# GNN layer kernel: finer table stores, carry-row setup moved ahead of the round loop, and a rescheduled layer-norm tail

A Trainium2 kernel in raw Bass, reviewed for correctness before it was run.

## The reference

~~~python
import numpy as np
import jax
import jax.numpy as jnp
def _softmax(x, axis=-1):
    return jax.nn.softmax(x, axis=axis)
def _gelu(x):
    return jax.nn.gelu(x, approximate=True)
def _silu(x):
    return jax.nn.silu(x)
def _sigmoid(x):
    return jax.nn.sigmoid(x)
def _layernorm(x, axis=-1, eps=1e-05):
    m = jnp.mean(x, axis=axis, keepdims=True)
    v = jnp.var(x, axis=axis, keepdims=True)
    return (x - m) / jnp.sqrt(v + eps)
def _scatter_add(tgt, idx, src, axis=0):
    return tgt.at[idx].add(src)
def _segment_sum(src, seg, n):
    return jax.ops.segment_sum(src, seg, n)
kernel_name = 'mk_gnn_resnorm_d1_gnn_r8_a1ea8f'
def setup_inputs(seed: int=0):
    np.random.seed(seed)
    _w = jnp.asarray
    def _rec_inputs():
        import jax
        import jax.numpy as jnp
        _gk = jax.random.key(seed)
        x = -0.0003713 + 1 * jax.random.normal(jax.random.fold_in(_gk, 1), (6250, 256), jnp.float32)
        src = jax.random.randint(jax.random.fold_in(_gk, 2), (100000,), 0, 6250, jnp.int32)
        dst = jnp.minimum((6250 * jax.random.uniform(jax.random.fold_in(_gk, 3), (100000,)) ** 2.0).astype(jnp.int32), 49999)
        _o = jnp.argsort(dst, stable=True)
        src = src[_o]
        dst = dst[_o]
        return (x, src, dst)
    x, src, dst = _rec_inputs()
    def _L0_gnn_setup():
        import jax, jax.numpy as jnp
        import numpy as np
        N_NODES = 6250
        N_EDGES = 100000
        D_IN = 256
        D_HID = 256
        D_OUT = 256
        key = jax.random.key(seed)
        k_x, k_e, k_w1, k_wm = jax.random.split(key, 4)
        input_matrix = jax.random.normal(k_x, (N_NODES, D_IN), dtype=jnp.float32)
        adjacency_coo_matrix = jax.random.randint(k_e, (2, N_EDGES), 0, N_NODES, dtype=jnp.int32)
        fc_w = jax.random.normal(k_w1, (D_IN, D_HID), dtype=jnp.float32) * (1.0 / np.sqrt(D_IN))
        fc_b = jnp.zeros((D_HID,), dtype=jnp.float32)
        lim = np.sqrt(6.0 / (D_IN + D_HID + D_OUT)).astype(np.float32)
        weights_matrix = jax.random.uniform(k_wm, (D_IN + D_HID, D_OUT), dtype=jnp.float32, minval=-lim, maxval=lim)
        return {'input_matrix': input_matrix, 'adjacency_coo_matrix': adjacency_coo_matrix, 'fc_w': fc_w, 'fc_b': fc_b, 'weights_matrix': weights_matrix}
    _L0_gnn_all = _L0_gnn_setup()
    _L0_gnn_in = {k: v for k, v in _L0_gnn_all.items() if k in ('fc_w', 'fc_b', 'weights_matrix')}
    del _L0_gnn_all
    return {'x': x, 'src': src, 'dst': dst, 'L0_gnn_fc_w': _L0_gnn_in['fc_w'], 'L0_gnn_fc_b': _L0_gnn_in['fc_b'], 'L0_gnn_weights_matrix': _L0_gnn_in['weights_matrix']}
def reference(x, src, dst, L0_gnn_fc_w, L0_gnn_fc_b, L0_gnn_weights_matrix):
    import jax
    import jax.numpy as jnp
    def _L0_gnn_ref(input_matrix, adjacency_coo_matrix, fc_w, fc_b, weights_matrix):
        import jax, jax.numpy as jnp
        import numpy as np
        N_NODES = 6250
        N_EDGES = 100000
        D_IN = 256
        D_HID = 256
        D_OUT = 256
        n_nodes = input_matrix.shape[0]
        edge_src = adjacency_coo_matrix[0]
        edge_trg = adjacency_coo_matrix[1]
        neighbors = input_matrix[edge_trg]
        neighbors_repr = jax.nn.relu(neighbors @ fc_w + fc_b)
        aggregated = jax.ops.segment_max(neighbors_repr, edge_src, num_segments=n_nodes)
        aggregated = jnp.maximum(aggregated, 0.0)
        concat = jnp.concatenate([input_matrix, aggregated], axis=1)
        return concat @ weights_matrix
    edge_index = jnp.stack([src, dst])
    x = _layernorm(x + _L0_gnn_ref(x, edge_index, L0_gnn_fc_w, L0_gnn_fc_b, L0_gnn_weights_matrix), axis=-1)
    return x
_drawn_inputs = setup_inputs
def setup_inputs(seed=0):
    import zlib
    import numpy as np
    out = dict(_drawn_inputs(seed))
    spreads = {'L0_gnn_fc_b': (0.0, 0.1)}
    factors = {}
    for name, (base, spread) in spreads.items():
        noise = np.random.default_rng([zlib.crc32(name.encode()), seed]).standard_normal(out[name].shape)
        drawn = base * np.exp(spread * noise) if base else spread * noise
        out[name] = jnp.asarray(drawn.astype(out[name].dtype))
    for name, factor in factors.items():
        out[name] = (out[name] * factor).astype(out[name].dtype)
    return out
~~~

## The kernel before

This version passed the check below.

~~~python
from contextlib import ExitStack
import concourse.bass as bass
from concourse import mybir
ALU = mybir.AluOpType
ACT = mybir.ActivationFunctionType
F32 = mybir.dt.float32
BF16 = mybir.dt.bfloat16
I32 = mybir.dt.int32
P = 128
D = 256
DC = D // P
NODES = 6250
NP = 125
NT = NODES // NP
SPREAD = 112
EDGES = 100000
EC = EDGES // NP
LOGW = 10
W = 1 << LOGW
LOGN = LOGW + 7
HALF = W // 2
DST_BITS = 13
MARK = 0x20000000
PAD_KEY = float(2.0 ** 127)
SEG0 = MARK >> DST_BITS
LEAD = 64
ROUNDS = -(-EDGES // P)
HR = 17
BODIES = ROUNDS // (2 * HR)
GATHER_GROUPS = [range(0, 4), range(4, 8), range(8, 12), range(12, 15), range(15, HR)]
STORE_PARTS = [(0, 12), (12, HR)]
FIX0 = P * ROUNDS
ZERO_ROW = FIX0 + P
TABLE = ZERO_ROW + 1
ROUNDER = float(3 << 22)
HG = 5
GROUPS = NT // HG
LOOPED = 4
NORM_LAG = 8
EPS = 1e-5
C_ID, C_TRI, C_IOTA, C_SIGN, C_ROW, C_ONE = 0, P, 2 * P, 3 * P, 3 * P + 8, 4 * P
C_ALL = 5 * P
def build(nc, x, src, dst, fc_w, fc_b, wm, consts, out):
    assert NP * NT == NODES and NP * EC == EDGES and 2 * HR * BODIES == ROUNDS and EC <= W
    ctx = ExitStack()
    with ctx:
        def sb(name, shape, dt):
            return ctx.enter_context(nc.sbuf_tensor(name, shape, dt))
        def ps(name, shape):
            return ctx.enter_context(nc.psum_tensor(name, shape, F32))
        def sem(name):
            return ctx.enter_context(nc.semaphore(name))
        keys_dram = nc.dram_tensor("sorted_keys", [LEAD + P * W], F32).ap()
        h_dram = nc.dram_tensor("h_rows", [NODES, D], F32).ap()
        table = nc.dram_tensor("running_max", [TABLE, D], F32).ap()
        table_rounds = table[0:FIX0, :].rearrange("(p c) f -> p c f", c=ROUNDS)
        base = sb("base", [P, NT * D], F32)
        cst = sb("cst", [P, C_ALL], F32)
        w_cat = sb("w_cat", [P, DC, 2 * D], F32)
        w2 = sb("w2", [P, DC, D], F32)
        bias = sb("bias", [1, D], F32)
        xt = sb("xt", [P, 2, DC, P], F32)
        ring = sb("ring", [P, 2 * HR, D], F32)
        runmax = sb("runmax", [P, 2 * HR, D], F32)
        srt = sb("srt", [P, ROUNDS + 1], F32)
        seg = sb("seg", [P, ROUNDS + 1], I32)
        nbr = sb("nbr", [P, ROUNDS], I32)
        same = sb("same", [P, ROUNDS], F32)
        node_p = sb("node_p", [P, ROUNDS], BF16)
        node_i = sb("node_i", [P, ROUNDS], BF16)
        nbr_now = sb("nbr_now", [P, 2, HR], I32)
        same_now = sb("same_now", [P, 2, HR], F32)
        iota = sb("iota", [P, P], BF16)
        hot_p = sb("hot_p", [P, 2, HR, P], BF16)
        hot_i = sb("hot_i", [P, 2, HR, NT], BF16)
        col = sb("col", [P, 16], F32)
        first_at = sb("first_at", [P, 1], I32)
        node_at = sb("node_at", [P, NT], I32)
        stats = sb("stats", [P, 2, HG, 6], F32)
        mv = sb("mv", [P, 2, HG, 2], F32)
        std = sb("std", [P, NT], F32)
        rstd = sb("rstd", [P, NT], F32)
        shift = sb("shift", [P, NT], F32)
        eps = sb("eps", [P, 1], F32)
        flat = ring[:, :, :].rearrange("p a b -> p (a b)")
        keys = [flat[:, 0:W], flat[:, W:2 * W]]
        signed = flat[:, 2 * W:3 * W]
        upper = flat[:, 3 * W:3 * W + HALF]
        src_in = flat[:, 4 * W:4 * W + EC].bitcast(I32)
        dst_in = flat[:, 5 * W:5 * W + EC].bitcast(I32)
        key_bits = keys[1].bitcast(I32)
        flat_max = runmax[:, :, :].rearrange("p a b -> p (a b)")
        node_f = flat_max[:, 20 * D:20 * D + ROUNDS]
        node_t = flat_max[:, 24 * D:24 * D + ROUNDS]
        xg = [runmax[:, s * HG:(s + 1) * HG, :] for s in range(2)]
        hg = [runmax[:, (2 + s) * HG:(3 + s) * HG, :] for s in range(2)]
        first_rows = ring[:, 20, :]
        fix_rows = ring[:, 21, :]
        carry_t = flat[:, 22 * D:22 * D + 2 * (P + 1)].rearrange("p (c n) -> p c n", c=2)
        w_row = flat[:, 25 * D:25 * D + P]
        w_diag = flat[:, 26 * D:26 * D + P]
        cnt, incl, last, first, e_p, s_p, t_a, t_b = (
            flat[:, 27 * D + n * 64:27 * D + n * 64 + NT] for n in range(8))
        agg = [ring[:, s * HG:(s + 1) * HG, :] for s in range(2)]
        tp = ps("tp", [P, W])
        bp = ps("bp", [P, W])
        xt_ps = ps("xt_ps", [P, 2, 512])
        mm_ps = ps("mm_ps", [P, 2, 512])
        cnt_ps = tp[:, 0:NT]
        off_ps = tp[:, HALF:HALF + 1]
        z_ps = bp[:, 0:D]
        wrow_ps = bp[:, HALF:HALF + P]
        carry_ps = xt_ps[:, 0, 0:D]
        ident = cst[:, C_ID:C_ID + P]
        tri = cst[:, C_TRI:C_TRI + P]
        ones = cst[:, C_ONE:C_ONE + P]
        L_FIRST, CONT, WHOLE, CARRY_ON, OFF = range(5)
        s_edges = sem("edges_loaded")
        s_consts = sem("consts_loaded")
        s_weights = sem("weights_loaded")
        s_x = [sem(f"x_loaded_{s}") for s in range(2)]
        s_wcat = sem("w_cat_ready")
        s_xt_t = sem("x_transposed")
        s_xt_c = sem("xt_copied")
        s_mm = sem("h_product_done")
        s_h = sem("h_evacuated")
        s_h_st = [sem(f"h_stored_{s}") for s in range(2)]
        s_sort = sem("sort_steps")
        s_signed = sem("signed_pieces")
        s_tr = sem("sort_transposes")
        s_up = sem("upper_copied")
        s_keys_st = sem("keys_stored")
        s_lead = sem("lead_stored")
        s_srt = sem("sorted_loaded")
        s_dec = sem("decoded")
        s_pre = sem("vector_setup")
        s_staged = sem("halves_staged")
        s_pool = sem("pool_halves")
        s_rows = [[sem(f"rows_{h}_{g}") for g in range(len(GATHER_GROUPS))] for h in range(2)]
        s_acc = sem("rounds_done")
        s_tab = [sem(f"table_stored_{h}") for h in range(2)]
        s_hot = sem("onehots_ready")
        s_hot_free = sem("onehots_free")
        s_cnt = sem("count_steps")
        s_off = sem("offsets_ready")
        s_first = sem("first_rows_loaded")
        s_zt = sem("carry_transposes")
        s_fix = sem("fix_steps")
        s_fix_st = sem("fix_rows_stored")
        s_agg = [sem(f"agg_loaded_{j}") for j in range(2 * HG)]
        s_at = sem("agg_transposed")
        s_at_c = sem("agg_copied")
        s_y = sem("agg_product_done")
        s_sum = sem("y_summed")
        s_stat = sem("statistics_ready")
        s_seen = sem("statistics_seen")
        s_var = sem("variance_ready")
        s_std = sem("deviation_ready")
        s_rstd = sem("rstd_ready")
        s_scale = sem("scales_ready")
        s_norm = sem("tiles_normed")
        s_out = sem("out_stored")
        PARTS = (slice(0, SPREAD), slice(SPREAD, NP))
        x_tiles = x.rearrange("(p i) f -> p i f", i=NT)
        h_tiles = h_dram.rearrange("(p i) f -> p i f", i=NT)
        out_rows = out.rearrange("(p i) f -> p (i f)", i=NT)
        SETUP = 4
        IN_PART = LOGW * (LOGW + 1) // 2
        level_end = {LOGW: SETUP + IN_PART}
        for k in range(LOGW + 1, LOGN + 1):
            level_end[k] = level_end[k - 1] + k + 1
        SORTED = level_end[LOGN]
        held = {LOGW: IN_PART % 2}
        for k in range(LOGW + 1, LOGN + 1):
            held[k] = (held[k - 1] + k) % 2
        def turned_end(k):
            return level_end[k - 1] + (k - LOGW) + 1
        def turned_held(k):
            return (held[k - 1] + k - LOGW) % 2
        state = runmax[:, 2 * HR - 1, :]
        zeros_p, zeros_i = hot_p[:, 0, 0, :], hot_i[:, 0, 0, :]
        FIX_DONE = 6
        CNT_DONE = 19
        DECODED = 17
        block = ctx.enter_context(nc.Block())
        @block.sync
        def _(sp):
            sp.dma_start(src_in[0:NP, :], src.rearrange("(p c) -> p c", c=EC)).then_inc(s_edges, 16)
            sp.dma_start(dst_in[0:NP, :], dst.rearrange("(p c) -> p c", c=EC)).then_inc(s_edges, 16)
            sp.dma_start(cst[:, :], consts).then_inc(s_consts, 16)
            def load_x(g):
                for part in PARTS:
                    sp.dma_start(xg[g % 2][part, :, :], x_tiles[part, g * HG:(g + 1) * HG, :]).then_inc(s_x[g % 2], 16)
            load_x(0)
            sp.dma_start(w_cat[:, :, 0:D], fc_w.rearrange("(c p) n -> p c n", c=DC)).then_inc(s_weights, 16)
            sp.dma_start(w_cat[:, :, D:2 * D], wm[0:D, :].rearrange("(c p) n -> p c n", c=DC)).then_inc(s_weights, 16)
            sp.dma_start(w2[:, :, :], wm[D:2 * D, :].rearrange("(c p) n -> p c n", c=DC)).then_inc(s_weights, 16)
            sp.dma_start(bias[:, :], fc_b.rearrange("(a n) -> a n", a=1)).then_inc(s_weights, 16)
            load_x(1)
            sp.wait_ge(s_consts, 16)
            sp.dma_start(keys_dram[LEAD - 1:LEAD].rearrange("(a n) -> a n", a=1),
                         cst[0:1, C_IOTA:C_IOTA + 1]).then_inc(s_lead, 16)
            sp.wait_ge(s_acc, 1)
            for h in range(2):
                sp.dma_start(table[ZERO_ROW:ZERO_ROW + 1, h * P:(h + 1) * P], state[0:1, h * P:(h + 1) * P]).then_inc(s_tab[h], 16)
            for g in range(GROUPS):
                sp.wait_ge(s_h, 2 + HG * (g + 1))
                for part in PARTS:
                    sp.dma_start(h_tiles[part, g * HG:(g + 1) * HG, :], hg[g % 2][part, :, :]).then_inc(s_h_st[g % 2], 16)
                if g + 2 < GROUPS:
                    sp.wait_ge(s_xt_t, HG * (g + 1))
                    load_x(g + 2)
            sp.wait_ge(s_sort, SORTED)
            sp.dma_start(keys_dram[LEAD:LEAD + P * W].rearrange("(p c) -> p c", c=W), keys[held[LOGN]]).then_inc(s_keys_st, 16)
            sp.wait_ge(s_keys_st, 16)
            sp.wait_ge(s_lead, 16)
            chunks = keys_dram[LEAD - 1:LEAD - 1 + P * ROUNDS].rearrange("(p c) -> p c", c=ROUNDS)
            sp.dma_start(srt[:, 0:ROUNDS], chunks).then_inc(s_srt, 16)
            ends = keys_dram[LEAD - 1 + ROUNDS:LEAD - 1 + ROUNDS + P * ROUNDS].rearrange("(p c) -> p c", c=ROUNDS)
            sp.dma_start(srt[:, ROUNDS:ROUNDS + 1], ends[:, 0:1], allow_slow_non_contiguous=True).then_inc(s_srt, 16)
            with sp.Fori(0, BODIES) as i:
                for h in range(2):
                    for a, e in STORE_PARTS:
                        sp.wait_ge(s_acc, 1 + 2 * HR * i + HR * h + e)
                        sp.dma_start(table_rounds[:, bass.ds(2 * HR * i + HR * h + a, e - a), :],
                                     runmax[:, h * HR + a:h * HR + e, :]).then_inc(s_tab[h], 16)
            sp.wait_ge(s_fix, FIX_DONE)
            sp.dma_start(table[FIX0:FIX0 + P, :], fix_rows).then_inc(s_fix_st, 16)
            with sp.Fori(0, GROUPS) as g:
                sp.wait_ge(s_norm, g * HG + HG)
                for part in PARTS:
                    sp.dma_start(out_rows[part, bass.ds(g * HG * D, HG * D)],
                                 base[part, bass.ds(g * HG * D, HG * D)]).then_inc(s_out, 16)
            sp.wait_ge(s_out, 32 * GROUPS)
            for s in range(2):
                sp.wait_ge(s_h_st[s], 32 * (GROUPS // 2))
        @block.gpsimd
        def _(pool):
            pool.wait_ge(s_consts, 16)
            pool.wait_ge(s_weights, 64)
            for c in range(DC):
                diag = w_cat[:, c, D + c * P:D + (c + 1) * P]
                pool.tensor_tensor(diag, diag, ident, ALU.add)
            pool.tensor_copy(iota[:, :], cst[:, C_IOTA:C_IOTA + P])
            pool.memset(eps[:, :], EPS).then_inc(s_wcat, 1)
            for s in range(2):
                pool.wait_ge(s_h_st[s], 32 * (GROUPS // 2))
            with pool.Fori(0, BODIES) as i:
                for h in range(2):
                    pool.wait_ge(s_staged, 2 * i + h + 1)
                    pool.sem_inc(s_pool, 1)
                    for g, rounds in enumerate(GATHER_GROUPS):
                        for r in rounds:
                            pool.indirect_dma_start(
                                ring[:, h * HR + r, :], None, h_dram,
                                bass.IndirectOffsetOnAxis(ap=nbr_now[:, h, r:r + 1], axis=0)).then_inc(s_rows[h][g], 16)
            for h in range(2):
                pool.wait_ge(s_tab[h], 16 + 32 * BODIES)
            pool.indirect_dma_start(first_rows, None, table[0:FIX0, :],
                                    bass.IndirectOffsetOnAxis(ap=first_at[:, :], axis=0)).then_inc(s_first, 16)
            pool.wait_ge(s_cnt, CNT_DONE)
            pool.wait_ge(s_fix_st, 16)
            for t in range(NT):
                if t >= 2 * HG:
                    pool.wait_ge(s_at, t - 2 * HG + 1)
                pool.indirect_dma_start(agg[t // HG % 2][:, t % HG, :], None, table,
                                        bass.IndirectOffsetOnAxis(ap=node_at[:, t:t + 1], axis=0)).then_inc(s_agg[t % (2 * HG)], 16)
        def h_products(pe, g, s):
            def turn(j):
                slot = (s * HG + j) % 2
                if j == 0:
                    pe.wait_ge(s_x[s], 16 * (g - s) + 32)
                pe.wait_ge(s_xt_c, g * HG + j + 1)
                for c in range(DC):
                    ins = pe.transpose(xt_ps[:, slot, c * P:c * P + NP], xg[s][0:NP, j, c * P:(c + 1) * P],
                                       ident[0:NP, 0:NP])
                ins.then_inc(s_xt_t, 1)
            def product(j):
                slot = (s * HG + j) % 2
                pe.wait_ge(s_xt_c, g * HG + j + 3)
                pe.wait_ge(s_h, g * HG + j + 1)
                for c in range(DC):
                    pe.matmul(mm_ps[0:NP, slot, :], xt[:, slot, c, 0:NP], w_cat[:, c, :], start=(c == 0), stop=False,
                              skip_group_check=True)
                pe.matmul(mm_ps[0:NP, slot, 0:D], ones[0:1, 0:NP], bias[0:1, :], start=False, stop=True,
                          skip_group_check=True).then_inc(s_mm, 1)
            turn(0)
            for j in range(HG):
                if j + 1 < HG:
                    turn(j + 1)
                product(j)
        def copy_turned(act, turned, copied, n, slot):
            act.wait_ge(turned, n + 1)
            act.copy(xt[:, slot, :, 0:NP],
                     xt_ps[:, slot, 0:D].rearrange("p (c n) -> p c n", c=DC)[:, :, 0:NP]).then_inc(copied, 1)
        def h_evacuate(act, g, s):
            copy_turned(act, s_xt_t, s_xt_c, g * HG, s * HG % 2)
            for j in range(HG):
                slot = (s * HG + j) % 2
                if j + 1 < HG:
                    copy_turned(act, s_xt_t, s_xt_c, g * HG + j + 1, 1 - slot)
                act.wait_ge(s_mm, g * HG + j + 1)
                if j == 0 and not (isinstance(g, int) and g < 2):
                    act.wait_ge(s_h_st[s], 16 * (g - s))
                act.activation(hg[s][0:NP, j, :], mm_ps[0:NP, slot, 0:D], ACT.Relu)
                act.copy(base[0:NP, bass.ds((g * HG + j) * D, D)], mm_ps[0:NP, slot, D:2 * D]).then_inc(s_h, 1)
        def level_base(k, per_level):
            return per_level * (k - LOGW - 1)
        def pairs(buf, d):
            v = buf.rearrange("p (a two d) -> p a two d", two=2, d=d)
            return v[:, :, 0, :], v[:, :, 1, :]
        @block.tensor
        def _(pe):
            pe.wait_ge(s_wcat, 1)
            for s in range(2):
                h_products(pe, s, s)
            with pe.Fori(1, LOOPED // 2) as b:
                for s in range(2):
                    h_products(pe, 2 * b + s, s)
            for k in range(LOGW + 1, LOGN + 1):
                for b in range(W // P):
                    if b % 2 == 0:
                        pe.wait_ge(s_signed, level_base(k, 4) + b // 2 + 1)
                    ins = pe.transpose(tp[:, b * P:(b + 1) * P], signed[:, b * P:(b + 1) * P], ident)
                    if b % 4 == 3:
                        ins.then_inc(s_tr, 1)
                pe.wait_ge(s_sort, turned_end(k))
                for b in (4, 5, 6, 7, 0, 1, 2, 3):
                    ins = pe.transpose(bp[:, b * P:(b + 1) * P], keys[turned_held(k)][:, b * P:(b + 1) * P], ident)
                    if b % 4 == 3:
                        ins.then_inc(s_tr, 1)
                g = LOOPED + k - LOGW - 1
                if g < GROUPS:
                    h_products(pe, g, g % 2)
            pe.wait_ge(s_dec, DECODED)
            pe.matmul(cnt_ps, zeros_p, zeros_i, start=True, stop=False, skip_group_check=True).then_inc(s_hot_free, 2)
            with pe.Fori(0, BODIES) as i:
                for h in range(2):
                    pe.wait_ge(s_hot, 2 * i + h + 1)
                    for r in range(HR):
                        ins = pe.matmul(cnt_ps, hot_p[:, h, r, :], hot_i[:, h, r, :], start=False, stop=False,
                                        skip_group_check=True)
                    ins.then_inc(s_hot_free, 1)
            pe.wait_ge(s_fix, 1)
            pe.matmul(wrow_ps, ones, w_diag, start=True, stop=True).then_inc(s_zt, 1)
            pe.wait_ge(s_acc, 1 + ROUNDS)
            for c in range(DC):
                ins = pe.transpose(z_ps[:, c * P:(c + 1) * P], state[:, c * P:(c + 1) * P], ident)
            ins.then_inc(s_zt, 1)
            pe.wait_ge(s_fix, 5)
            for c in range(DC):
                ins = pe.transpose(carry_ps[:, c * P:(c + 1) * P], carry_t[:, c, 0:P], ident)
            ins.then_inc(s_zt, 1)
            pe.wait_ge(s_cnt, 2)
            pe.matmul(off_ps, tri, incl[:, NT - 1:NT], start=True, stop=True).then_inc(s_off, 1)
            def turn(g, s, j):
                slot = (s * HG + j) % 2
                pe.wait_ge(s_agg[s * HG + j], 8 * (g - s) + 16)
                pe.wait_ge(s_at_c, g * HG + j + 1)
                for c in range(DC):
                    ins = pe.transpose(xt_ps[:, slot, c * P:(c + 1) * P], agg[s][:, j, c * P:(c + 1) * P], ident)
                ins.then_inc(s_at, 1)
            def product(g, s, j):
                slot = (s * HG + j) % 2
                pe.wait_ge(s_at_c, g * HG + j + 3)
                pe.wait_ge(s_sum, g * HG + j + 1)
                for c in range(DC):
                    ins = pe.matmul(mm_ps[0:NP, slot, 0:D], xt[:, slot, c, 0:NP], w2[:, c, :],
                                    start=(c == 0), stop=(c == DC - 1))
                ins.then_inc(s_y, 1)
            pe.wait_ge(s_fix, FIX_DONE)
            with pe.Fori(0, GROUPS // 2) as b:
                for s in range(2):
                    g = 2 * b + s
                    turn(g, s, 0)
                    for j in range(HG):
                        if j + 1 < HG:
                            turn(g, s, j + 1)
                        product(g, s, j)
        @block.scalar
        def _(act):
            act.sem_inc(s_xt_c, 2)
            act.sem_inc(s_h, 2)
            act.sem_inc(s_at_c, 2)
            for s in range(2):
                h_evacuate(act, s, s)
            with act.Fori(1, LOOPED // 2) as b:
                for s in range(2):
                    h_evacuate(act, 2 * b + s, s)
            for k in range(LOGW + 1, LOGN + 1):
                act.wait_ge(s_sort, level_end[k - 1])
                for q in range(4):
                    cols = slice(q * W // 4, (q + 1) * W // 4)
                    act.mul(signed[:, cols], keys[held[k - 1]][:, cols],
                            cst[:, C_SIGN + k - LOGW:C_SIGN + k - LOGW + 1]).then_inc(s_signed, 1)
                for h in range(2):
                    act.wait_ge(s_tr, level_base(k, 4) + h + 1)
                    act.copy(upper[:, h * HALF // 2:(h + 1) * HALF // 2].rearrange("p (a d) -> p a d", d=1 << (k - LOGW - 1)),
                             pairs(tp[:, h * HALF:(h + 1) * HALF], 1 << (k - LOGW - 1))[1]).then_inc(s_up, 1)
                act.wait_ge(s_tr, level_base(k, 4) + 3)
                act.copy(upper, bp[:, HALF:W]).then_inc(s_up, 1)
                g = LOOPED + k - LOGW - 1
                if g < GROUPS:
                    h_evacuate(act, g, g % 2)
            def stage(h, t):
                act.copy(nbr_now[:, h, :], nbr[:, bass.ds(t, HR)])
                act.copy(same_now[:, h, :], same[:, bass.ds(t, HR)]).then_inc(s_staged, 1)
            act.wait_ge(s_dec, 5)
            for h in range(2):
                stage(h, h * HR)
            with act.Fori(0, BODIES - 1) as i:
                for h in range(2):
                    act.wait_ge(s_acc, 1 + 2 * HR * i + (h + 1) * HR)
                    stage(h, 2 * HR * (i + 1) + h * HR)
            def deviation(g, s):
                act.wait_ge(s_var, g + 1)
                act.activation(std[0:NP, bass.ds(g * HG, HG)], mv[0:NP, s, :, 1], ACT.Sqrt,
                               bias=eps[0:NP, :]).then_inc(s_std, 1)
            def normalise(n, scaled=None):
                if scaled is not None:
                    act.wait_ge(s_scale, scaled)
                y = base[0:NP, bass.ds(n * D, D)]
                act.activation(y, y, ACT.Identity, bias=shift[0:NP, bass.ds(n, 1)],
                               scale=rstd[0:NP, bass.ds(n, 1)]).then_inc(s_norm, 1)
            def tail_group(g, s, warm):
                for j in range(HG):
                    copy_turned(act, s_at, s_at_c, g * HG + j, (s * HG + j) % 2)
                    if j == 1 and warm > 0:
                        deviation(g - 1, 1 - s)
                    back = (NORM_LAG - j + HG - 1) // HG
                    if warm >= back:
                        normalise(g * HG + j - NORM_LAG, g - back + 1 if (j - NORM_LAG) % HG == 0 else None)
            tail_group(0, 0, 0)
            tail_group(1, 1, 1)
            with act.Fori(1, GROUPS // 2) as b:
                tail_group(2 * b, 0, 2)
                tail_group(2 * b + 1, 1, 2)
            deviation(GROUPS - 1, 1)
            for n in range(NT - NORM_LAG, NT):
                normalise(n, n // HG + 1 if n % HG == 0 else None)
        @block.vector
        def _(dve):
            dve.sem_inc(s_sum, 2)
            dve.memset(state, 0.0).then_inc(s_acc, 1)
            dve.memset(keys[1], PAD_KEY).then_inc(s_sort, 1)
            dve.wait_ge(s_sort, 1)
            dve.wait_ge(s_edges, 32)
            dve.tensor_scalar(key_bits[0:NP, 0:EC], src_in[0:NP, :], DST_BITS, MARK, ALU.logical_shift_left,
                              ALU.bitwise_or).then_inc(s_sort, 1)
            dve.wait_ge(s_sort, 2)
            dve.tensor_tensor(key_bits[0:NP, 0:EC], key_bits[0:NP, 0:EC], dst_in[0:NP, :], ALU.bitwise_or).then_inc(s_sort, 1)
            dve.wait_ge(s_sort, 3)
            dve.wait_ge(s_consts, 16)
            dve.tensor_scalar(keys[0], keys[1], cst[:, C_SIGN:C_SIGN + 1], None, ALU.mult).then_inc(s_sort, 1)
            steps = SETUP
            cur = 0
            def exchange(low, high, out_low, out_high):
                nonlocal steps
                dve.wait_ge(s_sort, steps)
                dve.tensor_tensor(out_low, low, high, ALU.min)
                dve.tensor_tensor(out_high, low, high, ALU.max).then_inc(s_sort, 1)
                steps += 1
            def columns_apart(d):
                nonlocal cur
                exchange(*pairs(keys[cur], d), *pairs(keys[1 - cur], d))
                cur = 1 - cur
            for k in range(1, LOGW + 1):
                d = 1 << (k - 1)
                low, high = pairs(keys[cur], d)
                out_low, out_high = pairs(keys[1 - cur], d)
                exchange(low, high[:, :, ::-1], out_low, out_high[:, :, ::-1])
                cur = 1 - cur
                for e in range(k - 2, -1, -1):
                    columns_apart(1 << e)
            for k in range(LOGW + 1, LOGN + 1):
                d = 1 << (k - LOGW - 1)
                for h in range(2):
                    dve.wait_ge(s_up, level_base(k, 3) + h + 1)
                    half = slice(h * HALF, (h + 1) * HALF)
                    exchange(pairs(tp[:, half], d)[0],
                             upper[:, h * HALF // 2:(h + 1) * HALF // 2].rearrange("p (a d) -> p a d", d=d),
                             *pairs(keys[1 - cur][:, half], d))
                cur = 1 - cur
                for e in range(k - LOGW - 2, -1, -1):
                    columns_apart(1 << e)
                dve.wait_ge(s_tr, level_base(k, 4) + 4)
                dve.wait_ge(s_up, level_base(k, 3) + 3)
                exchange(bp[:, 0:HALF], upper, keys[1 - cur][:, 0:HALF], keys[1 - cur][:, HALF:W])
                cur = 1 - cur
                for e in range(LOGW - 2, -1, -1):
                    columns_apart(1 << e)
            assert steps == SORTED and cur == held[LOGN]
            def linked(semaphore, start=0):
                count = start
                def link(ins):
                    nonlocal count
                    count += 1
                    ins.then_inc(semaphore, 1)
                    dve.wait_ge(semaphore, count)
                return link
            link = linked(s_dec)
            dve.wait_ge(s_srt, 32)
            bits = srt[:, :].bitcast(I32)
            link(dve.tensor_scalar(seg[:, :], bits, DST_BITS, None, ALU.logical_shift_right))
            link(dve.tensor_scalar(nbr[:, :], bits[:, 1:], (1 << DST_BITS) - 1, None, ALU.bitwise_and))
            link(dve.tensor_tensor(same[:, :], seg[:, 1:], seg[:, 0:ROUNDS], ALU.is_equal))
            link(dve.tensor_copy(col[:, CONT:CONT + 1], same[:, 0:1]))
            link(dve.memset(same[:, 0:1], 0.0))
            link(dve.tensor_scalar(node_f, seg[:, 1:], float(-SEG0), None, ALU.add))
            link(dve.tensor_scalar(node_t, node_f, 1.0 / NT, -(NT - 1) / (2.0 * NT), ALU.mult, ALU.add))
            link(dve.tensor_scalar(node_t, node_t, ROUNDER, None, ALU.add))
            link(dve.tensor_scalar(node_t, node_t, -ROUNDER, None, ALU.add))
            link(dve.tensor_copy(node_p[:, :], node_t))
            link(dve.scalar_tensor_tensor(out=node_i[:, :], in0=node_t, scalar=float(-NT), in1=node_f,
                                          op0=ALU.mult, op1=ALU.add))
            link(dve.tensor_scalar(node_t, node_f, node_f[:, 0:1], 0.0, ALU.is_equal, ALU.add,
                                   accum_out=col[:, L_FIRST:L_FIRST + 1]))
            link(dve.tensor_scalar(col[:, WHOLE:WHOLE + 1], col[:, L_FIRST:L_FIRST + 1], float(ROUNDS), None, ALU.is_equal))
            link(dve.tensor_tensor(col[:, CARRY_ON:CARRY_ON + 1], col[:, WHOLE:WHOLE + 1], col[:, CONT:CONT + 1], ALU.mult))
            link(dve.tensor_tensor(first_at[:, :], col[:, L_FIRST:L_FIRST + 1], cst[:, C_ROW:C_ROW + 1], ALU.add))
            link(dve.memset(hot_p[:, 0, 0, :], 0.0))
            link(dve.memset(hot_i[:, 0, 0, :], 0.0))
            dve.wait_ge(s_wcat, 1)
            with dve.Fori(0, BODIES) as i:
                for h in range(2):
                    t0 = 2 * HR * i + HR * h
                    dve.wait_ge(s_tab[h], 32 * i + 16)
                    for g, rounds in enumerate(GATHER_GROUPS):
                        if g == 2:
                            dve.wait_ge(s_hot_free, 2 * i + h + 1)
                            dve.tensor_tensor(hot_p[:, h, :, :], iota[:, :].unsqueeze(1).to_broadcast([P, HR, P]),
                                              node_p[:, bass.ds(t0, HR)].unsqueeze(2).to_broadcast([P, HR, P]), ALU.is_equal)
                            dve.tensor_tensor(hot_i[:, h, :, :], iota[:, 0:NT].unsqueeze(1).to_broadcast([P, HR, NT]),
                                              node_i[:, bass.ds(t0, HR)].unsqueeze(2).to_broadcast([P, HR, NT]),
                                              ALU.is_equal).then_inc(s_hot, 1)
                        dve.wait_ge(s_rows[h][g], 16 * len(rounds) * i + 16 * len(rounds))
                        for r in rounds:
                            dve.wait_ge(s_acc, t0 + r + 1)
                            slot = h * HR + r
                            dve.scalar_tensor_tensor(out=runmax[:, slot, :], in0=runmax[:, slot - 1 if slot else 2 * HR - 1, :],
                                                     scalar=same_now[:, h, r:r + 1], in1=ring[:, slot, :],
                                                     op0=ALU.mult, op1=ALU.max).then_inc(s_acc, 1)
            dve.wait_ge(s_acc, 1 + ROUNDS)
            fix = linked(s_fix)
            fix(dve.tensor_scalar(w_diag, ident, col[:, CARRY_ON:CARRY_ON + 1], None, ALU.mult))
            dve.wait_ge(s_zt, 1)
            fix(dve.tensor_copy(w_row, wrow_ps))
            fix(dve.memset(carry_t[:, :, 0:1], 0.0))
            dve.wait_ge(s_zt, 2)
            for c in range(DC):
                fix(dve.tensor_tensor_scan(carry_t[:, c, 1:P + 1], w_row, z_ps[:, c * P:(c + 1) * P], 0.0, ALU.mult, ALU.max))
            link = linked(s_cnt)
            dve.wait_ge(s_hot_free, 2 + 2 * BODIES)
            link(dve.tensor_copy(cnt, cnt_ps))
            link(dve.tensor_tensor_scan(incl, ones[:, 0:NT], cnt, 0.0, ALU.mult, ALU.add))
            dve.wait_ge(s_off, 1)
            link(dve.tensor_copy(col[:, OFF:OFF + 1], off_ps))
            link(dve.tensor_scalar(last, incl, col[:, OFF:OFF + 1], -1.0, ALU.add, ALU.add))
            link(dve.tensor_tensor(first, last, cnt, ALU.subtract))
            middle = (ROUNDS - 1) / 2.0
            link(dve.tensor_scalar(e_p, last, 1.0 / ROUNDS, -middle / ROUNDS, ALU.mult, ALU.add))
            link(dve.tensor_scalar(e_p, e_p, ROUNDER, None, ALU.add))
            link(dve.tensor_scalar(e_p, e_p, -ROUNDER, None, ALU.add))
            link(dve.tensor_scalar(s_p, first, 1.0 / ROUNDS, (1 - middle) / ROUNDS, ALU.mult, ALU.add))
            link(dve.tensor_scalar(s_p, s_p, ROUNDER, None, ALU.add))
            link(dve.tensor_scalar(s_p, s_p, -ROUNDER, None, ALU.add))
            link(dve.tensor_tensor(t_a, e_p, s_p, ALU.not_equal))
            link(dve.tensor_tensor(t_b, e_p, last, ALU.subtract))
            link(dve.scalar_tensor_tensor(out=t_b, in0=t_b, scalar=float(FIX0), in1=t_a, op0=ALU.add, op1=ALU.mult))
            link(dve.tensor_tensor(last, last, t_b, ALU.add))
            link(dve.tensor_scalar(t_a, cnt, 0.0, None, ALU.is_equal))
            link(dve.tensor_scalar(t_b, last, -1.0, float(ZERO_ROW), ALU.mult, ALU.add))
            link(dve.tensor_tensor(t_b, t_b, t_a, ALU.mult))
            link(dve.tensor_tensor(node_at[:, :], last, t_b, ALU.add))
            dve.wait_ge(s_zt, 3)
            dve.wait_ge(s_first, 16)
            dve.scalar_tensor_tensor(out=fix_rows, in0=carry_ps, scalar=col[:, CONT:CONT + 1], in1=first_rows,
                                     op0=ALU.mult, op1=ALU.max).then_inc(s_fix, 1)
            def scales(g, s):
                cols = bass.ds(g * HG, HG)
                dve.wait_ge(s_std, g + 1)
                dve.reciprocal(rstd[0:NP, cols], std[0:NP, cols]).then_inc(s_rstd, 1)
                dve.wait_ge(s_rstd, g + 1)
                dve.scalar_tensor_tensor(out=shift[0:NP, cols], in0=mv[0:NP, s, :, 0], scalar=-1.0,
                                         in1=rstd[0:NP, cols], op0=ALU.mult, op1=ALU.mult).then_inc(s_scale, 1)
            def tail_group(g, s, warm):
                def add(j):
                    n = g * HG + j
                    dve.wait_ge(s_y, n + 1)
                    y = base[0:NP, bass.ds(n * D, D)]
                    dve.tensor_tensor(y, mm_ps[0:NP, (s * HG + j) % 2, 0:D], y, ALU.add).then_inc(s_sum, 1)
                def statistics(j):
                    n = g * HG + j
                    dve.wait_ge(s_sum, n + 3)
                    dve.sem_inc(s_seen, 1)
                    dve.bn_stats(stats[0:NP, s, j, :], base[0:NP, bass.ds(n * D, D)]).then_inc(s_stat, 1)
                add(0)
                for j in range(HG):
                    if j + 1 < HG:
                        add(j + 1)
                    statistics(j)
                    if warm and j == 2:
                        scales(g - 1, 1 - s)
                dve.wait_ge(s_stat, g * HG + HG)
                dve.sem_inc(s_seen, 1)
                for j in range(HG):
                    ins = dve.bn_aggr(mv[0:NP, s, j, :], stats[0:NP, s, j, :])
                ins.then_inc(s_var, 1)
            tail_group(0, 0, False)
            tail_group(1, 1, True)
            with dve.Fori(1, GROUPS // 2) as b:
                tail_group(2 * b, 0, True)
                tail_group(2 * b + 1, 1, True)
            scales(GROUPS - 1, 1)
def kernel(x, src, dst, L0_gnn_fc_w, L0_gnn_fc_b, L0_gnn_weights_matrix):
    import numpy as np
    import concourse.bacc as bacc
    from concourse.bass_utils import run_bass_kernel_spmd
    p = np.arange(P)
    consts = np.zeros((P, C_ALL), np.float32)
    consts[:, C_ID:C_ID + P] = np.eye(P)
    consts[:, C_TRI:C_TRI + P] = p[:, None] < p[None, :]
    consts[:, C_IOTA:C_IOTA + P] = p[None, :]
    down = [(p >> n) & 1 for n in range(8)]
    for n in range(8):
        consts[:, C_SIGN + n] = 1 - 2 * (down[n] if n == 0 else down[n] ^ down[n - 1])
    consts[:, C_ROW] = p * ROUNDS - 1
    consts[:, C_ONE:C_ONE + P] = 1
    given = {"x": x, "src": src, "dst": dst, "fc_w": L0_gnn_fc_w, "fc_b": L0_gnn_fc_b,
             "wm": L0_gnn_weights_matrix, "consts": consts}
    nc = bacc.Bacc("TRN2", target_bir_lowering=False, num_devices=1)
    arrays, args = {}, []
    for name, a in given.items():
        a = np.ascontiguousarray(a)
        arrays[f"in_{name}"] = a
        args.append(nc.dram_tensor(f"in_{name}", a.shape, mybir.dt.from_np(a.dtype), kind="ExternalInput").ap())
    out = nc.dram_tensor("out_y", (NODES, D), F32, kind="ExternalOutput").ap()
    build(nc, *args, out)
    return run_bass_kernel_spmd(nc, [arrays], core_ids=[0]).results[0]["out_y"]
~~~

## The change

The change shortens the critical path around the running-max round loop and the normalising tail. The running-max table is stored in three parts per half instead of two, and one-hot building starts one gather group earlier. The carry weights (`w_diag`, `w_row`, the zero column of `carry_t`) get their own SBUF tensors, so they can be prepared before the loop. In the tail the Scalar engine normalises exactly two groups behind, and the Vector engine normalises the last group itself under a new semaphore, `s_last`.

~~~diff
--- before.py
+++ after.py
@@ -27,17 +27,17 @@
 ROUNDS = -(-EDGES // P)
 HR = 17
 BODIES = ROUNDS // (2 * HR)
 GATHER_GROUPS = [range(0, 4), range(4, 8), range(8, 12), range(12, 15), range(15, HR)]
-STORE_PARTS = [(0, 12), (12, HR)]
+STORE_PARTS = [(0, 8), (8, 14), (14, HR)]
 FIX0 = P * ROUNDS
 ZERO_ROW = FIX0 + P
 TABLE = ZERO_ROW + 1
 ROUNDER = float(3 << 22)
 HG = 5
 GROUPS = NT // HG
 LOOPED = 4
-NORM_LAG = 8
+NORM_LAG = 2 * HG
 EPS = 1e-5
 C_ID, C_TRI, C_IOTA, C_SIGN, C_ROW, C_ONE = 0, P, 2 * P, 3 * P, 3 * P + 8, 4 * P
 C_ALL = 5 * P
 def build(nc, x, src, dst, fc_w, fc_b, wm, consts, out):
@@ -81,8 +81,11 @@
         std = sb("std", [P, NT], F32)
         rstd = sb("rstd", [P, NT], F32)
         shift = sb("shift", [P, NT], F32)
         eps = sb("eps", [P, 1], F32)
+        w_diag = sb("w_diag", [P, P], F32)
+        w_row = sb("w_row", [P, P], F32)
+        carry_t = sb("carry_t", [P, DC, P + 1], F32)
         flat = ring[:, :, :].rearrange("p a b -> p (a b)")
         keys = [flat[:, 0:W], flat[:, W:2 * W]]
         signed = flat[:, 2 * W:3 * W]
         upper = flat[:, 3 * W:3 * W + HALF]
@@ -95,11 +98,8 @@
         xg = [runmax[:, s * HG:(s + 1) * HG, :] for s in range(2)]
         hg = [runmax[:, (2 + s) * HG:(3 + s) * HG, :] for s in range(2)]
         first_rows = ring[:, 20, :]
         fix_rows = ring[:, 21, :]
-        carry_t = flat[:, 22 * D:22 * D + 2 * (P + 1)].rearrange("p (c n) -> p c n", c=2)
-        w_row = flat[:, 25 * D:25 * D + P]
-        w_diag = flat[:, 26 * D:26 * D + P]
         cnt, incl, last, first, e_p, s_p, t_a, t_b = (
             flat[:, 27 * D + n * 64:27 * D + n * 64 + NT] for n in range(8))
         agg = [ring[:, s * HG:(s + 1) * HG, :] for s in range(2)]
         tp = ps("tp", [P, W])
@@ -158,8 +158,9 @@
         s_std = sem("deviation_ready")
         s_rstd = sem("rstd_ready")
         s_scale = sem("scales_ready")
         s_norm = sem("tiles_normed")
+        s_last = sem("last_group_normed")
         s_out = sem("out_stored")
         PARTS = (slice(0, SPREAD), slice(SPREAD, NP))
         x_tiles = x.rearrange("(p i) f -> p i f", i=NT)
         h_tiles = h_dram.rearrange("(p i) f -> p i f", i=NT)
@@ -225,13 +226,17 @@
                         sp.dma_start(table_rounds[:, bass.ds(2 * HR * i + HR * h + a, e - a), :],
                                      runmax[:, h * HR + a:h * HR + e, :]).then_inc(s_tab[h], 16)
             sp.wait_ge(s_fix, FIX_DONE)
             sp.dma_start(table[FIX0:FIX0 + P, :], fix_rows).then_inc(s_fix_st, 16)
-            with sp.Fori(0, GROUPS) as g:
-                sp.wait_ge(s_norm, g * HG + HG)
+            def store(g):
                 for part in PARTS:
                     sp.dma_start(out_rows[part, bass.ds(g * HG * D, HG * D)],
                                  base[part, bass.ds(g * HG * D, HG * D)]).then_inc(s_out, 16)
+            with sp.Fori(0, GROUPS - 1) as g:
+                sp.wait_ge(s_norm, g * HG + HG)
+                store(g)
+            sp.wait_ge(s_last, HG)
+            store(GROUPS - 1)
             sp.wait_ge(s_out, 32 * GROUPS)
             for s in range(2):
                 sp.wait_ge(s_h_st[s], 32 * (GROUPS // 2))
         @block.gpsimd
@@ -254,9 +259,9 @@
                             pool.indirect_dma_start(
                                 ring[:, h * HR + r, :], None, h_dram,
                                 bass.IndirectOffsetOnAxis(ap=nbr_now[:, h, r:r + 1], axis=0)).then_inc(s_rows[h][g], 16)
             for h in range(2):
-                pool.wait_ge(s_tab[h], 16 + 32 * BODIES)
+                pool.wait_ge(s_tab[h], 16 + 16 * len(STORE_PARTS) * BODIES)
             pool.indirect_dma_start(first_rows, None, table[0:FIX0, :],
                                     bass.IndirectOffsetOnAxis(ap=first_at[:, :], axis=0)).then_inc(s_first, 16)
             pool.wait_ge(s_cnt, CNT_DONE)
             pool.wait_ge(s_fix_st, 16)
@@ -331,8 +336,10 @@
                         ins.then_inc(s_tr, 1)
                 g = LOOPED + k - LOGW - 1
                 if g < GROUPS:
                     h_products(pe, g, g % 2)
+            pe.wait_ge(s_fix, 1)
+            pe.matmul(wrow_ps, ones, w_diag[:, :], start=True, stop=True).then_inc(s_zt, 1)
             pe.wait_ge(s_dec, DECODED)
             pe.matmul(cnt_ps, zeros_p, zeros_i, start=True, stop=False, skip_group_check=True).then_inc(s_hot_free, 2)
             with pe.Fori(0, BODIES) as i:
                 for h in range(2):
@@ -340,10 +347,8 @@
                     for r in range(HR):
                         ins = pe.matmul(cnt_ps, hot_p[:, h, r, :], hot_i[:, h, r, :], start=False, stop=False,
                                         skip_group_check=True)
                     ins.then_inc(s_hot_free, 1)
-            pe.wait_ge(s_fix, 1)
-            pe.matmul(wrow_ps, ones, w_diag, start=True, stop=True).then_inc(s_zt, 1)
             pe.wait_ge(s_acc, 1 + ROUNDS)
             for c in range(DC):
                 ins = pe.transpose(z_ps[:, c * P:(c + 1) * P], state[:, c * P:(c + 1) * P], ident)
             ins.then_inc(s_zt, 1)
@@ -424,21 +429,21 @@
                                scale=rstd[0:NP, bass.ds(n, 1)]).then_inc(s_norm, 1)
             def tail_group(g, s, warm):
                 for j in range(HG):
                     copy_turned(act, s_at, s_at_c, g * HG + j, (s * HG + j) % 2)
-                    if j == 1 and warm > 0:
+                    if j == 2 and warm > 0:
                         deviation(g - 1, 1 - s)
-                    back = (NORM_LAG - j + HG - 1) // HG
-                    if warm >= back:
-                        normalise(g * HG + j - NORM_LAG, g - back + 1 if (j - NORM_LAG) % HG == 0 else None)
+                    if warm > 1:
+                        normalise(g * HG + j - NORM_LAG, g - 1 if j == 0 else None)
             tail_group(0, 0, 0)
             tail_group(1, 1, 1)
             with act.Fori(1, GROUPS // 2) as b:
                 tail_group(2 * b, 0, 2)
                 tail_group(2 * b + 1, 1, 2)
-            deviation(GROUPS - 1, 1)
-            for n in range(NT - NORM_LAG, NT):
-                normalise(n, n // HG + 1 if n % HG == 0 else None)
+            for n in range(NT - NORM_LAG, NT - HG):
+                if n == NT - HG - 2:
+                    deviation(GROUPS - 1, 1)
+                normalise(n, GROUPS - 1 if n == NT - NORM_LAG else None)
         @block.vector
         def _(dve):
             dve.sem_inc(s_sum, 2)
             dve.memset(state, 0.0).then_inc(s_acc, 1)
@@ -519,15 +524,20 @@
             link(dve.tensor_tensor(col[:, CARRY_ON:CARRY_ON + 1], col[:, WHOLE:WHOLE + 1], col[:, CONT:CONT + 1], ALU.mult))
             link(dve.tensor_tensor(first_at[:, :], col[:, L_FIRST:L_FIRST + 1], cst[:, C_ROW:C_ROW + 1], ALU.add))
             link(dve.memset(hot_p[:, 0, 0, :], 0.0))
             link(dve.memset(hot_i[:, 0, 0, :], 0.0))
+            fix = linked(s_fix)
+            fix(dve.tensor_scalar(w_diag[:, :], ident, col[:, CARRY_ON:CARRY_ON + 1], None, ALU.mult))
+            fix(dve.memset(carry_t[:, :, 0:1], 0.0))
+            dve.wait_ge(s_zt, 1)
+            fix(dve.tensor_copy(w_row[:, :], wrow_ps))
             dve.wait_ge(s_wcat, 1)
             with dve.Fori(0, BODIES) as i:
                 for h in range(2):
                     t0 = 2 * HR * i + HR * h
-                    dve.wait_ge(s_tab[h], 32 * i + 16)
+                    dve.wait_ge(s_tab[h], 16 * len(STORE_PARTS) * i + 16)
                     for g, rounds in enumerate(GATHER_GROUPS):
-                        if g == 2:
+                        if g == 1:
                             dve.wait_ge(s_hot_free, 2 * i + h + 1)
                             dve.tensor_tensor(hot_p[:, h, :, :], iota[:, :].unsqueeze(1).to_broadcast([P, HR, P]),
                                               node_p[:, bass.ds(t0, HR)].unsqueeze(2).to_broadcast([P, HR, P]), ALU.is_equal)
                             dve.tensor_tensor(hot_i[:, h, :, :], iota[:, 0:NT].unsqueeze(1).to_broadcast([P, HR, NT]),
@@ -539,17 +549,11 @@
                             slot = h * HR + r
                             dve.scalar_tensor_tensor(out=runmax[:, slot, :], in0=runmax[:, slot - 1 if slot else 2 * HR - 1, :],
                                                      scalar=same_now[:, h, r:r + 1], in1=ring[:, slot, :],
                                                      op0=ALU.mult, op1=ALU.max).then_inc(s_acc, 1)
-            dve.wait_ge(s_acc, 1 + ROUNDS)
-            fix = linked(s_fix)
-            fix(dve.tensor_scalar(w_diag, ident, col[:, CARRY_ON:CARRY_ON + 1], None, ALU.mult))
-            dve.wait_ge(s_zt, 1)
-            fix(dve.tensor_copy(w_row, wrow_ps))
-            fix(dve.memset(carry_t[:, :, 0:1], 0.0))
             dve.wait_ge(s_zt, 2)
             for c in range(DC):
-                fix(dve.tensor_tensor_scan(carry_t[:, c, 1:P + 1], w_row, z_ps[:, c * P:(c + 1) * P], 0.0, ALU.mult, ALU.max))
+                fix(dve.tensor_tensor_scan(carry_t[:, c, 1:P + 1], w_row[:, :], z_ps[:, c * P:(c + 1) * P], 0.0, ALU.mult, ALU.max))
             link = linked(s_cnt)
             dve.wait_ge(s_hot_free, 2 + 2 * BODIES)
             link(dve.tensor_copy(cnt, cnt_ps))
             link(dve.tensor_tensor_scan(incl, ones[:, 0:NT], cnt, 0.0, ALU.mult, ALU.add))
@@ -598,9 +602,9 @@
                 for j in range(HG):
                     if j + 1 < HG:
                         add(j + 1)
                     statistics(j)
-                    if warm and j == 2:
+                    if warm and j == 3:
                         scales(g - 1, 1 - s)
                 dve.wait_ge(s_stat, g * HG + HG)
                 dve.sem_inc(s_seen, 1)
                 for j in range(HG):
@@ -611,8 +615,12 @@
             with dve.Fori(1, GROUPS // 2) as b:
                 tail_group(2 * b, 0, True)
                 tail_group(2 * b + 1, 1, True)
             scales(GROUPS - 1, 1)
+            dve.wait_ge(s_scale, GROUPS)
+            for n in range(NT - HG, NT):
+                y = base[0:NP, n * D:(n + 1) * D]
+                dve.tensor_scalar(y, y, rstd[0:NP, n:n + 1], shift[0:NP, n:n + 1], ALU.mult, ALU.add).then_inc(s_last, 1)
 def kernel(x, src, dst, L0_gnn_fc_w, L0_gnn_fc_b, L0_gnn_weights_matrix):
     import numpy as np
     import concourse.bacc as bacc
     from concourse.bass_utils import run_bass_kernel_spmd
~~~

## The check

The check is the build for the chip, then a run in the instruction-level simulator with its race detector on. The run must end, and the outputs must be finite and agree with the reference within bounds. The ways it can end:

A. it passes
B. a data race: two accesses to the same memory (SBUF, PSUM or DRAM) that nothing orders, a PSUM bank conflict among them
C. a semaphore race: a wait that different increments can meet, or an increment or clear that is not ordered with a wait and can change what the wait sees
D. deadlock or hang: instructions wait on each other for ever, whether the build finds the cycle, the simulator stops, or the run times out
E. NaN or inf turns up in an output or on the way
F. wrong values: finite, but they differ from the reference by more than the check allows
G. a read of memory that was never written or still holds another tile's data, or an access out of bounds
H. the build refuses the kernel: no space, an operand or instruction that the hardware rules do not allow, or a check of the builder such as low-precision accumulation
I. the chip stops the program with an error

## The review, before the run

**Table stores and `s_tab`.** `STORE_PARTS` is now (0,8), (8,14), (14,17), which covers all 17 slots.
- Each half adds 48 per body, after 16 from the zero row. The Vector wait is `16 * len(STORE_PARTS) * i + 16`, exactly everything issued before body i for that half. A partial mix of the three DMAs therefore cannot satisfy it.
- Pool waits for 16 + 48·23 = 1120, the full total. No other engine waits on `s_tab`.
- Each store waits `1 + 2 * HR * i + HR * h + e`, so slots a..e-1 are complete. Vector may read slot e-1 meanwhile, and both accesses are reads.

**Carry setup moved before the loop.** This was the most suspect move, because ring slots 22–26 are gather targets. The three buffers are now separate tensors.
- They add 512 + 512 + 1032 bytes per partition to about 162 KB, well inside the usable space.
- The `s_fix` order is w_diag 1, memset 2, w_row 3, scans 4 and 5, `fix_rows` 6. TensorE waits 1, 5 and 6, and SP waits 6, so every wait still names the right step.
- `s_zt` stays 1 (wrow), 2 (z), 3 (carry).
- No cycle: TensorE reaches the early wrow matmul after the sort levels and h products. None of those need the Vector round loop.

**PSUM for `wrow_ps`.** It is the second bank of `bp`, last read by `act.copy(upper, bp[:, HALF:W])` at k=17.
- The chain is `s_up` → Vector's last exchanges → `s_sort` SORTED → key store → `s_srt` → decode → `s_fix` 1 → matmul, so the write is ordered after that read.
- Vector's copy out of `wrow_ps` may overlap the count matmuls, which use the first bank of `tp`. `z_ps` is in the other bank of `bp`.

**Removed `dve.wait_ge(s_acc, 1 + ROUNDS)`.** The next Vector work waits `s_zt` ≥ 2. TensorE raises that only after its own `pe.wait_ge(s_acc, 1 + ROUNDS)`. Later writes to `cnt` and `fix_rows` in the ring follow all round reads. The `first_rows` gather follows the last table store, which also waited for the last round.

**One-hots at g == 1.** `s_hot_free` ≥ 2i+h+1 means the matmuls of body i-1, half h are finished (2 initial + 2(i-1) + h + 1). Moving the block earlier only changes when Vector waits. `iota` is covered by `s_wcat`.

**Tail counts.** With lag 10, tile `g*HG + j - 10` belongs to group g-2, and its scales give `s_scale` = g-1, the value waited at j == 0.
- The loop normalises tiles 0–39 and the epilogue 40–44, so `s_norm` ends at 45. SP's loop of 9 groups waits up to 45.
- The epilogue waits `s_scale` ≥ 9, met by `scales(8)` in Vector's group 9 at j == 3. That needs `deviation(8)`, issued in Scalar's group 9 at j == 2.
- `deviation(9)` is issued before tile 43 and needs `s_var` 10, which needs nothing from the remaining normalises. Vector's group-g adds at j ≤ 3 need Scalar copies up to j = 4, and of the scales those wait only on group g-2's. No cycle.

**`mv` reuse.** Two slots. `scales(g-2)` in group g-1 waits for Scalar's read through `s_std`, before `bn_aggr` in group g overwrites the slot.

**Last group on Vector.** This place deserves the least trust, because it adds a writer of `base`.
- The adds were waited through `s_sum` in `statistics`, and bn_stats through `s_stat` ≥ 50. `rstd` is covered by `s_rstd`, and `shift` by the new `dve.wait_ge(s_scale, GROUPS)`.
- Scalar stops at tile 44, so there is no second writer. SP waits `s_last` ≥ 5, and `s_out` still totals 320.
- The operands are two fp32 `[125,1]` pointer scalars. VectorE page "VectorE: DVE Perf Modes" of the Trainium skill requires two such scalars to share a dtype, and they do.
- Input and output are the same access pattern, so in-place use does not shift data. Multiply then add gives the same affine result as `ACT.Identity` up to rounding.

**Shapes.** `carry_t[:, c, 1:P + 1]`, `w_row[:, :]` and `z_ps` slices are all [128,128]. Column 0 is memset, so TensorE's `carry_t[:, c, 0:P]` is fully written. Integer `bass.ds` was already used elsewhere.

Chances: A 91%, B 3%, C 1%, D 1.5%, E 0.5%, F 1%, G 0.5%, H 1%, I 0.5%.
Forecast: A

## The result

The version passed the check.

## An earlier try

An earlier version of this change failed with a semaphore race:

~~~text
SemaphoreRace: SP (I-3054) waits for semaphore $164 tiles_normed >= 45, which can be met by Activation (I-1943) (incremented it to 41), Activation (I-1944) (incremented it to 42), Activation (I-1945) (incremented it to 43), Activation (I-1948) (incremented it to 44), Activation (I-1949) (incremented it to 45) and also by Activation (I-1943) (incremented it to 41), Activation (I-1944) (incremented it to 42), Activation (I-1945) (incremented it to 43), DVE (I-3025) (incremented it to 46), DVE (I-3026) (incremented it to 47), DVE (I-3027) (incremented it to 48), DVE (I-3028) (incremented it to 49), DVE (I-3029) (incremented it to 50): on hardware the wait may pass after either.
~~~

From that version to this one:

~~~diff
--- before.py
+++ after.py
@@ -159,6 +159,7 @@
         s_rstd = sem("rstd_ready")
         s_scale = sem("scales_ready")
         s_norm = sem("tiles_normed")
+        s_last = sem("last_group_normed")
         s_out = sem("out_stored")
         PARTS = (slice(0, SPREAD), slice(SPREAD, NP))
         x_tiles = x.rearrange("(p i) f -> p i f", i=NT)
@@ -226,11 +227,15 @@
                                      runmax[:, h * HR + a:h * HR + e, :]).then_inc(s_tab[h], 16)
             sp.wait_ge(s_fix, FIX_DONE)
             sp.dma_start(table[FIX0:FIX0 + P, :], fix_rows).then_inc(s_fix_st, 16)
-            with sp.Fori(0, GROUPS) as g:
-                sp.wait_ge(s_norm, g * HG + HG)
+            def store(g):
                 for part in PARTS:
                     sp.dma_start(out_rows[part, bass.ds(g * HG * D, HG * D)],
                                  base[part, bass.ds(g * HG * D, HG * D)]).then_inc(s_out, 16)
+            with sp.Fori(0, GROUPS - 1) as g:
+                sp.wait_ge(s_norm, g * HG + HG)
+                store(g)
+            sp.wait_ge(s_last, HG)
+            store(GROUPS - 1)
             sp.wait_ge(s_out, 32 * GROUPS)
             for s in range(2):
                 sp.wait_ge(s_h_st[s], 32 * (GROUPS // 2))
@@ -614,7 +619,7 @@
             dve.wait_ge(s_scale, GROUPS)
             for n in range(NT - HG, NT):
                 y = base[0:NP, n * D:(n + 1) * D]
-                dve.tensor_scalar(y, y, rstd[0:NP, n:n + 1], shift[0:NP, n:n + 1], ALU.mult, ALU.add).then_inc(s_norm, 1)
+                dve.tensor_scalar(y, y, rstd[0:NP, n:n + 1], shift[0:NP, n:n + 1], ALU.mult, ALU.add).then_inc(s_last, 1)
 def kernel(x, src, dst, L0_gnn_fc_w, L0_gnn_fc_b, L0_gnn_weights_matrix):
     import numpy as np
     import concourse.bacc as bacc
~~~

## Which parts matter

Each of these was run through the same check:

- the change without its part at lines 229 to 258 (from `with sp.Fori(0, GROUPS) as g:`) of the kernel before: failed with a data race ("RaceCondition: Single-core race (core 0) / WRITE(ring) without proper synchronization with prior op WRITE(ring) that updates rows_1_0 to 1472, but this WRITE only waited on rows_1_0 >= 1408. Both are SDMA packets (numbered per (queue, engine) ring, over the whole run, in the order their producers registered them): prior is packets on SWDGE queue 0 (qPoolDynamic) engines 0,1,2,3,4,5,6,7,8,9,10,11,12,13,14,15 (#768 on engine 0); current is packets on SWDGE queue 0 (qPoolDynamic) engines 0,1,2,3,4,5,6,7,8,9,10,11,12,13,14,15 (#782 on engine 0): same ring (e")

## Why

**One producer per semaphore for the output stores.** The last five tiles are now normalised on the Vector engine. Those instructions end in `.then_inc(s_last, 1)`, and SP waits with `sp.wait_ge(s_last, HG)` before it stores that group. The earlier try incremented `s_norm` from both engines and failed on SP's wait for 45.

The numbers in that message follow from the code. Scalar's epilogue runs n = 40, 41, 42, then `deviation(GROUPS - 1, 1)` at n = 43, then tiles 43 and 44. Vector's last group waits for `dve.wait_ge(s_scale, GROUPS)`, which needs that deviation. Of the epilogue's five increments, only those to 41, 42 and 43 are therefore ordered before Vector's five. The last two are not, so Vector's increments could stand in for them. Group 8 could then be stored while tiles 43 and 44 were still unnormalised.

Now `s_norm` has one producer and ends at 45. SP's loop `sp.Fori(0, GROUPS - 1)` waits for at most 8·5 + 5 = 45.

**The table-store count on Pool.** Three parts give 48 per body and half, so the total is 16 + 48·23 = 1120. The line is `pool.wait_ge(s_tab[h], 16 + 16 * len(STORE_PARTS) * BODIES)`.

The run without the part at lines 229 to 258 restores 16 + 32·23 = 752, which is reached in trip 15, since trips 0 to 14 give 736. It failed with a race of two writes to `ring`. The value 1472 is 16·4·23, the last trip's total for group 0 of half 1. Slot 20 is r = 3 of that half and is also `first_rows`. The gather into `first_rows` was ordered only after 1408 = 64·22, one trip short.

That run also restored SP's ten-trip loop on `s_norm`, which would wait for 50 against a final 45. The race was reported first, so that hang was not observed.

**The table-store count on Vector.** `dve.wait_ge(s_tab[h], 16 * len(STORE_PARTS) * i + 16)` asks for everything issued for that half before trip i. The stores of trip i for that half need rounds which Vector runs only after this wait, so no later store can fill the count. Left at `32 * i + 16`, trip 1 would wait for 48 of 64, and Vector could overwrite `runmax` slots still being stored (not run).

**Carry setup before the loop.** `w_diag`, `w_row` and `carry_t` now have their own tensors. In their old ring slots (22, 23, 25 and 26) the gathers would have overwritten values prepared before the loop (not run).

In TensorE's code the wrow matmul now stands before the round loop. In Vector's code `dve.wait_ge(s_zt, 1)` also stands before its loop. Had the matmul stayed after TensorE's loop, TensorE would wait in its first trip for `s_hot`, which Vector raises only past its own wait for `s_zt`, and both would stop (not run).

The `s_fix` steps keep TensorE's waits right: 1 is `w_diag`, 2 the memset, 3 `w_row`, 4 and 5 the scans.

**The removed round wait.** `dve.wait_ge(s_zt, 2)` covers it, because TensorE raises 2 only after `pe.wait_ge(s_acc, 1 + ROUNDS)`.

**What stays open.** The runs decide the `s_last` split and the restored part as a whole. Vector's wait on `s_tab`, the carry move, the earlier one-hots and the new normalising lag rest on reading the code and on the final pass. Nothing shown says whether the kernel became faster.

## On a chip

No run on a chip and no timing is shown, so both the result there and any gain stay open. The new in-place `tensor_scalar(y, y, ...)` has identical input and output patterns; the wrong results measured in "VectorE: DVE Perf Modes" of the Trainium skill were for partly overlapping ones, so that page neither condemns nor measures this case.

## The review in hindsight

The forecast was right. Two steps decided it. One was the recount of `s_tab` to 16 + 48·23 = 1120 on Pool, together with the matching Vector wait; the run with the old Pool wait restored failed in exactly that area. The other was ending `s_norm` at 45 with SP's loop waiting for no more than 45, and covering the last group by `s_last` ≥ 5.

The review also named the last group on Vector as the place deserving least trust, and the earlier try failed there.

Its reason was narrower than the evidence. It wrote that the place "adds a writer of `base`" and closed it with "Scalar stops at tile 44, so there is no second writer". That settles who writes the tiles, but it does not say why `s_norm` could not also count them. The position of `deviation(GROUPS - 1, 1)` before tile 43 leaves two of Scalar's increments unordered with Vector's five, which is why a separate semaphore is not merely tidy.

## What to carry to other kernels

When part of a job moves to another engine, check who increments the semaphore that reports it. Two engines whose increments are not ordered must not raise one counter that a third engine waits on at less than the full total, where increments outside that count could stand in for counted ones, even when that total is right. When a transfer is split into more parts, recount every wait on its semaphore on every engine; the run with the old count let a gather write a ring slot that an earlier gather could still be writing.
